# A change to a kernel

A Trainium2 kernel in raw Bass. Each change is traced through the code before it is run; then its result is given, and at the end why.

## The inputs

The reference program's inputs, by name, type and shape:

~~~text
x: float32 [2, 1024, 256]
cond_1024: float32 [2, 256]
L0_cond_ln1_w: float32 [256]
L0_cond_ln1_b: float32 [256]
L0_cond_ln2_w: float32 [256]
L0_cond_ln2_b: float32 [256]
L0_cond_wq: float32 [256, 256]
L0_cond_bq: float32 [256]
L0_cond_wk: float32 [256, 256]
L0_cond_bk: float32 [256]
L0_cond_wv: float32 [256, 256]
L0_cond_bv: float32 [256]
L0_cond_wo: float32 [256, 256]
L0_cond_bo: float32 [256]
L0_cond_wt_attn: float32 [256, 512]
L0_cond_bt_attn: float32 [512]
L0_cond_wt_ffn: float32 [256, 512]
L0_cond_bt_ffn: float32 [512]
L0_cond_w1: float32 [256, 1024]
L0_cond_b1: float32 [1024]
L0_cond_w2: float32 [1024, 256]
L0_cond_b2: float32 [256]
~~~

## The kernel

This version passes the check below. Parts that the changes do not touch are left out, as marked.

~~~python
from contextlib import ExitStack
import concourse.bass as bass
from concourse import mybir
F32 = mybir.dt.float32
F32R = mybir.dt.float32r
BF16 = mybir.dt.bfloat16
ACT = mybir.ActivationFunctionType
ALU = mybir.AluOpType
AX_X = mybir.AxisListType.X
P = 128
EPS = 1e-5
TERMS = [(0, 0), (0, 1), (1, 0), (0, 2), (2, 0), (1, 1)]
LN_W, LN_B, BT, COND, BQ, BK, B1, B2 = (0, 12), (2, 14), (4, 16), 8, 20, 22, 24, 32
NFIRST, NCOLS = 12, 34
def layer_program(nc, x, cond, ln1_w, ln1_b, ln2_w, ln2_b, wq, bq, wk, bk, wv, bv, wo, bo,
                  wt_attn, bt_attn, wt_ffn, bt_ffn, w1, b1, w2, b2, out):
    B, S, D = x.shape
    F = w1.shape[1]
    H = 16
    HD = D // H
    DC = D // P
    FC = F // P
    NT = B * S // P
    TB = S // P
    HG = 4
    NG = B * H // HG
    VW = HD + 1
    NTERM = len(TERMS)
    KS = NTERM * HD
    SLOTS = 3
    HS = S // 512
    STEPS = HS * TB
    TG = B * S // 512
    SCALE = float(HD) ** -0.5
# ... lines 35 to 37 left out
    with ExitStack() as ctx:
        def sb(name, shape, dt):
            return ctx.enter_context(nc.sbuf_tensor(name, shape, dt))
        def sem(name):
            return ctx.enter_context(nc.semaphore(name))
# ... lines 43 to 47 left out
        wv_sb = sb("wv_sb", [P, DC, D], F32)
        wo_sb = sb("wo_sb", [P, DC, D], F32)
        w1_sb = sb("w1_sb", [P, DC, F], F32)
        w2_sb = sb("w2_sb", [P, FC, D], F32)
        cols = sb("cols", [P, NCOLS], F32)
        bv_wide = sb("bv_wide", [P, B, H, VW], F32)
        bo_all = sb("bo_all", [P, D], F32)
        ident = sb("ident", [P, P], F32)
        ident_bf = sb("ident_bf", [P, P], BF16)
        t_mod = sb("t_mod", [P, 8, B], F32)
        mod_one = sb("mod_one", [P, 2, DC, B], F32)
        mod_mul = sb("mod_mul", [P, 2, DC, B], F32)
        mod_add = sb("mod_add", [P, 2, DC, B], F32)
        bn = sb("bn", [P, NT, 6], F32)
        mean_var = sb("mean_var", [P, NT, 2], F32)
        eps_col = sb("eps_col", [P, 1], F32)
        std = sb("std", [P, NT + 1], F32)
        rstd = sb("rstd", [P, NT], F32)
        rest = sb("rest", [P, 2, 512], F32)
        row_max = sb("row_max", [P, 2, TB], F32)
        neg_max = sb("neg_max", [P, 2, 2, TB], BF16)
        neg_max_t = sb("neg_max_t", [16, HG, P], BF16)
        rsum = sb("rsum", [P, 4 * HG], F32)
        with ExitStack() as first_use:
            def sb1(name, shape, dt):
                return first_use.enter_context(nc.sbuf_tensor(name, shape, dt))
            wt_sb = sb1("wt_sb", [P, 2, DC, 2 * D], F32)
            v_all = sb1("v_all", [P, NG, TB, HG * VW], F32)
            work = sb1("work", [P, 4096], F32)
            parts = sb1("parts", [P, 2 * 3, B * DC * S], BF16)
            stack = sb1("stack", [P, SLOTS * HG * 2, S], BF16)
        w1_low = sb("w1_low", [P, DC, F], F32R)
        w2_low = sb("w2_low", [P, FC, D], F32R)
        sb("unused_of_v_all", [P, 8 * D + NG * TB * HG * VW - 2 * DC * F], F32)
        HID_RING = 4
        hid_full = sb("hid_full", [P, HID_RING, 512], F32)
        mlp_out_t = sb("mlp_out_t", [P, DC, 512], F32)
        sb("unused_of_work", [P, 4096 - (HID_RING + DC) * 512], F32)
        w1_high = sb("w1_high", [P, DC, F], F32R)
        w2_high = sb("w2_high", [P, FC, D], F32R)
        attn_t = sb("attn_t", [P, 2, DC, 512], F32)
        xhat2 = sb("xhat2", [P, 2, 4, D], F32)
        xn2_high = sb("xn2_high", [P, DC, TG * 512], F32R)
        after_slot = {name: sb(name, [P, 8 * 512], F32R) for name in
                      sorted(("hid_high", "hid_low", "xn2_low"),
                             key=lambda n: (NG - 3 + ("xn2_low", "hid_high", "hid_low").index(n)) % SLOTS)}
        hid_high = after_slot["hid_high"][:, :].rearrange("p (f t) -> p f t", f=FC)
        hid_low = after_slot["hid_low"][:, :].rearrange("p (f t) -> p f t", f=FC)
        xn2_low = after_slot["xn2_low"][:, :].rearrange("p (c t) -> p c t", c=DC)
        first_rows, other_rows = rest[0:NFIRST, 0, 0:P], rest[0:NCOLS - NFIRST, 1, 0:P]
        out_t = rest[:, 0, :]
        xn_t = work[:, :].rearrange("p (c t) -> p c t", c=DC)
        probs = work[:, :].rearrange("p (a j q) -> p a j q", a=2, j=HG)
        xhat = attn_sb[:, :, :, :, :].rearrange("p n t o f -> p (n t o f)").rearrange("p (t d) -> p t d", d=D)
        attn_out = attn_sb[:, :, :, :, :]
        psum = ctx.enter_context(nc.psum_tensor("psum", [P, 8, 512], F32))
        ST_BANK, PV_BANK, MISC_BANK = 4, 6, 7
        first_rows_in, other_rows_in = sem("first_rows_in"), sem("other_rows_in")
        wt_in = [sem("wt_attn_in"), sem("wt_ffn_in")]
        x_in = [sem(f"x_in{tg}") for tg in range(TG)]
        wqk_in, wv_in, late_in = sem("wqk_in"), sem("wv_in"), sem("late_in")
        bv_wide_made, bv_in = sem("bv_wide_made"), sem("bv_in")
        ident_made, ones_made, v_ones_made = sem("ident_made"), sem("ones_made"), sem("v_ones_made")
        cols_psum, cols_ready = sem("cols_psum"), sem("cols_ready")
        mod_psum, mod_step = sem("mod_psum"), sem("mod_step")
        stats_step, var_ready, std_ready, rstd_ready = (
            sem("stats_step"), sem("var_ready"), sem("std_ready"), sem("rstd_ready"))
        xhat_ready, xn_ready = sem("xhat_ready"), sem("xn_ready")
        a_psum = sem("a_psum")
        high_ready, rest_ready, mid_ready, parts_ready = (
            sem("high_ready"), sem("rest_ready"), sem("mid_ready"), sem("parts_ready"))
        full_ready = sem("full_ready")
        v_ready = sem("v_ready")
        stack_in = [sem(f"stack_in{j}") for j in range(HG)]
        smax_psum, smax_read, neg_ready = sem("smax_psum"), sem("smax_read"), sem("neg_ready")
        row_max_done, neg_high = sem("row_max_done"), sem("neg_high")
        misc_psum = sem("misc_psum")
        neg_t_ready = sem("neg_t_ready")
        max_row_in = [sem(f"max_row_in{j}") for j in range(HG)]
        st_psum, probs_ready = sem("st_psum"), sem("probs_ready")
        pv_step = sem("pv_step")
        v_group_ready, out_t_ready = sem("v_group_ready"), sem("out_t_ready")
        rsum_ready, attn_ready = sem("rsum_ready"), sem("attn_ready")
        bo_added, w_high_made, w_split = sem("bo_added"), sem("w_high_made"), sem("w_split")
        c_psum = sem("c_psum")
        attn_t_ready, x1_ready = sem("attn_t_ready"), sem("x1_ready")
        stats2_step, var2_ready, std2_ready, rstd2_ready = (
            sem("stats2_step"), sem("var2_ready"), sem("std2_ready"), sem("rstd2_ready"))
        xhat2_ready, xn2_full_ready, xn2_high_ready, xn2_ready = (
            sem("xhat2_ready"), sem("xn2_full_ready"), sem("xn2_high_ready"), sem("xn2_ready"))
        hid_psum, hid_full_ready, hid_high_ready, hid_ready = (
            sem("hid_psum"), sem("hid_full_ready"), sem("hid_high_ready"), sem("hid_ready"))
        mlp_out_psum, mlp_out_t_ready = sem("mlp_out_psum"), sem("mlp_out_t_ready")
        out_psum, out_ready, out_stored = sem("out_psum"), sem("out_ready"), sem("out_stored")
        a_jobs = []
        for b in range(B):
            tgs = range(b * TG // B, (b + 1) * TG // B)
            a_jobs += [("T", b, tg, c) for tg in tgs for c in range(DC)]
            for c in range(DC):
                a_jobs += [(kind, b, tg, c) for tg in tgs for kind in "QK"]
            a_jobs += [("V", b, tg, pair) for tg in tgs for pair in range(2)]
        EARLY = (HG + 1) * TB - 2
        A_RING = 3
        JOBS_BEFORE = 11
        JOB_COST = {"T": 1, "Q": 4, "K": 4, "V": 4}
        def tiles_by(i):
            def cost(jobs):
                return sum(JOB_COST[job[0]] for job in jobs[JOBS_BEFORE:])
            return EARLY * cost(a_jobs[:i]) // cost(a_jobs[:-1])
        def early_tiles(i):
            return range(tiles_by(max(i - 1, 0)), tiles_by(i))
        a_index = {job: i for i, job in enumerate(a_jobs)}
        qk_jobs = [job for job in a_jobs if job[0] in "QK"]
        def jobs(*names):
            return [(name[0], int(name[1]), c) for name in names for c in range(2)]
        A_OF_GROUP_6 = [("A", 2, 0), ("A", 3, 0)]
        c_early = {0: jobs("A0"), 1: jobs("A1"), 2: [("O", 0, 0)], 3: [("O", 0, 1)], 4: [("O", 1, 0)],
                   5: [("O", 1, 1)], 7: A_OF_GROUP_6, 9: [("T", 0, 0)], 10: [("T", 0, 1)],
                   11: [("T", 1, 0)], 12: [("T", 1, 1)]}
        DEV2_STEP = 7
        HIDDEN_STEPS = {13: 0, 14: 1}
        c_middle_a, c_middle_o, c_late = [("A", 2, 1), ("A", 3, 1)], jobs("O2", "O3"), jobs("T2", "T3")
        c_order = [job for step in c_early for job in c_early[step]] + c_middle_a + c_middle_o + c_late
        c_index = {job: i for i, job in enumerate(c_order)}
        def c_bank(kind, tg, c):
            if (kind, tg, c) in A_OF_GROUP_6:
                return tg % 2
            if tg < 2:
                return c
            return (6 if kind == "T" or tg == 3 else 4) + c
        LAST_MAX_STEP = (NG - 1) * STEPS - 4
        def st_bank(tile):
            return (4, 5, 2, 3)[tile % HG] if tile // HG > LAST_MAX_STEP else ST_BANK + tile % 2
        def a_read(i):
            kind, b, tg, c = a_jobs[i]
            if kind == "T":
                return xn_ready, DC * tg + c + 1
            if kind == "V":
                return v_ready, 2 * (2 * tg + c + 1)
            return high_ready if b else rest_ready, qk_jobs.index(a_jobs[i]) + 1
        def c_read(kind, tg, c):
            done = {"A": attn_t_ready, "O": x1_ready, "T": xn2_full_ready}[kind]
            return done, [x for x in c_order if x[0] == kind].index((kind, tg, c)) + 1
        def c_before(job):
            return [x for x in c_order[:c_order.index(job)] if c_bank(*x) == c_bank(*job)][-1:]
        def token_slice(b, c, tg):
            at = (b * DC + c) * S + (tg % (TG // B)) * 512
            return slice(at, at + 512)
        def head_in_stack(slot, j, side, first, size):
            return bass.ds(slot + ((2 * j + side) * S + first), size)
        def slot_of(group):
            return (group % SLOTS) * (HG * 2 * S)
        def misc_use(group, j):
            return j + 1 if group == 0 else HG + 6 * (group - 1) + j + 1 + (j >= 2)
        stack_flat = stack[:, :, :].rearrange("p a t -> p (a t)")
        parts_flat = parts[:, :, :]
        def load_x(engine, tg):
            tiles = slice(4 * tg, 4 * tg + 4)
            engine.dma_start(x_sb[:, tiles, :], x_tiles[:, tiles, :]).then_inc(x_in[tg], 16)
        block = ctx.enter_context(nc.Block())
        @block.sync
        def _(sp):
            def load_rows(rows, at, vec, landed):
                r = vec.rearrange("(r k) -> r k", k=P)
                sp.dma_start(rows[at:at + r.shape[0], :], r).then_inc(landed, 16)
            for at, vec in ((LN_W[0], ln1_w), (LN_B[0], ln1_b), (BT[0], bt_attn)):
                load_rows(first_rows, at, vec, first_rows_in)
            for dst, src in ((wq_sb, wq), (wk_sb, wk)):
                sp.dma_start(dst[:, :, :], src.rearrange("(c k) n -> k c n", k=P)).then_inc(wqk_in, 16)
            for at, vec in ((LN_W[1], ln2_w), (LN_B[1], ln2_b), (BT[1], bt_ffn), (BQ, bq), (BK, bk), (B1, b1), (B2, b2)):
                load_rows(other_rows, at - NFIRST, vec, other_rows_in)
            load_x(sp, 2)
            load_x(sp, 3)
            sp.dma_start(wt_sb[:, 1, :, :], wt_ffn.rearrange("(c k) n -> k c n", k=P)).then_inc(wt_in[1], 16)
            sp.dma_start(wv_sb[:, :, :], wv.rearrange("(c k) n -> k c n", k=P)).then_inc(wv_in, 16)
            sp.wait_ge(bv_wide_made, 1)
            for b in range(B):
                sp.dma_start(bv_wide[:, b, :, 0:HD], bv.rearrange("(h d) -> h d", d=HD).partition_broadcast(P)).then_inc(bv_in, 16)
            for dst, src in ((wo_sb, wo), (w1_sb, w1), (w2_sb, w2)):
                sp.dma_start(dst[:, :, :], src.rearrange("(c k) n -> k c n", k=P)).then_inc(late_in, 16)
            for dst, src in ((bo_all, bo),):
                sp.dma_start(dst[:, :], src.partition_broadcast(P)).then_inc(late_in, 16)
            def load_head(group, pair, odd, j):
                p0 = 64 * odd + 16 * j
                slot = (group % SLOTS) * (HG * 2)
                for t, (a, b) in enumerate(TERMS):
                    src = parts_flat[p0:p0 + HD, a:4 + b:3 + b - a, bass.ds(pair * S, S)]
                    at = slot + 2 * j
                    sp.dma_start(stack[t * HD:(t + 1) * HD, bass.ds(at, 2), :], src).then_inc(stack_in[j], 16)
            def store_max(group, j):
                slot = slot_of(group)
                sp.wait_ge(neg_t_ready, 4 * group + j + 1)
                for part in range(2):
                    sp.dma_start(stack_flat[KS + part:KS + part + 1, head_in_stack(slot, j, 0, 0, S)],
                                 neg_max_t[part * TB:(part + 1) * TB, j, :]).then_inc(max_row_in[j], 16)
            sp.wait_ge(parts_ready, 4)
            for j in range(HG):
                load_head(0, 0, 0, j)
            for j in range(HG):
                sp.wait_ge(stack_in[j], 16 * NTERM)
                load_head(1, 0, 1, j)
                store_max(0, j)
            sp.wait_ge(parts_ready, len(qk_jobs))
            for group in range(2, NG):
                sp.wait_ge(st_psum, (group - 2) * (STEPS * HG) + 1)
# ... lines 253 to 256 left out
            for j in range(HG):
                store_max(NG - 1, j)
            with sp.Fori(0, TG) as tg:
                for pair in range(2):
                    sp.wait_ge(out_ready, 2 + tg * 2 + (pair + 1))
                    sp.dma_start(out_tiles[:, bass.ds(tg * 4 + 2 * pair, 2), :],
                                 x_sb[:, bass.ds(tg * 4 + 2 * pair, 2), :]).then_inc(out_stored, 16)
            sp.wait_ge(out_stored, 16 * 2 * TG)
        @block.gpsimd
        def _(pool):
# ... lines 267 to 280 left out
            def low_part(i):
                kind, b, tg, c = qk_jobs[i]
                side = 3 * (kind == "K")
                pool.wait_ge(mid_ready, i + 1)
                nc.gpsimd.tensor_tensor(parts[:, side + 2, token_slice(b, c, tg)], rest[:, i % 2, :],
                                        parts[:, side + 1, token_slice(b, c, tg)],
                                        ALU.subtract).then_inc(parts_ready, 1)
            def rest_part(i):
                kind, b, tg, c = qk_jobs[i]
                pool.wait_ge(full_ready, i - len(qk_jobs) // B + 1)
                pool.wait_ge(high_ready, i + 1)
                nc.gpsimd.tensor_tensor(rest[:, i % 2, :], rest[:, i % 2, :],
                                        parts[:, 3 * (kind == "K"), token_slice(b, c, tg)],
                                        ALU.subtract).then_inc(rest_ready, 1)
            first_of_1 = len(qk_jobs) // B
            for i in range(first_of_1):
                low_part(i)
            for i in range(first_of_1, len(qk_jobs)):
                rest_part(i)
                if i > first_of_1:
                    low_part(i - 1)
            low_part(len(qk_jobs) - 1)
            bv_groups = bv_wide[:, :, :, :].rearrange("p b h w -> p (b h w)").rearrange("p (n w) -> p n w", n=NG)
            def fill_v(group, half):
                chunks = slice(half * 4, half * 4 + 4)
                nc.gpsimd.tensor_tensor(
                    v_group[:, chunks, :, 0:VW],
                    v_all[:, bass.ds(group, 1), chunks, :].rearrange("p n k (j w) -> p (n k) j w", j=HG),
                    bv_groups[:, bass.ds(group, 1), :].rearrange("p n (j w) -> p n j w", j=HG).broadcast_to([P, 4, HG, VW]),
                    ALU.add).then_inc(v_group_ready, 1)
# ... lines 311 to 318 left out
            def refill_v(group):
                for half in range(2):
                    pool.wait_ge(pv_step, group * STEPS - (4 - 4 * half))
                    fill_v(group, half)
# ... lines 323 to 326 left out
            def split_weight(i, high, low, w):
                nc.gpsimd.tensor_copy(high[:, :, :], w[:, :, :]).then_inc(w_high_made, 1)
                pool.wait_ge(w_high_made, i + 1)
                nc.gpsimd.tensor_tensor(low[:, :, :], w[:, :, :], high[:, :, :], ALU.subtract).then_inc(w_split, 1)
# ... lines 331 to 335 left out
        def _(pe):
# ... lines 337 to 341 left out
            def modulation(which):
                pe.wait_ge(wt_in[which], 16)
                for f in range(4):
                    for c in range(DC):
                        last = nc.tensor.matmul(psum[:, 1 + which, f * B:(f + 1) * B],
                                                wt_sb[:, which, c, f * P:(f + 1) * P],
                                                cols[:, COND + c:COND + c + 3:2],
                                                start=(c == 0), stop=(c == DC - 1))
                last.then_inc(mod_psum, 1)
# ... lines 351 to 354 left out
            def scores_for_max(tile, slot, j, qc, half):
                if half == 0 and tile >= 2:
                    pe.wait_ge(smax_read, tile - 1)
                last = nc.tensor.matmul(
                    psum[:, 2 * (qc % 2) + half, :],
                    stack_flat[0:KS, head_in_stack(slot, j, 0, qc * P, P)],
                    stack_flat[0:KS, head_in_stack(slot, j, 1, half * 512, 512)],
                    start=True, stop=True)
                if half == 1:
                    last.then_inc(smax_psum, 1)
            def turn_max(head, j):
                if head:
                    pe.wait_ge(neg_t_ready, head)
                pe.wait_ge(neg_ready, head + 1)
                nc.tensor.transpose(psum[0:16, MISC_BANK, 0:64].bitcast(BF16),
                                    neg_max[:, j % 2, :, :].rearrange("p a t -> p (a t)"),
                                    ident_bf[:, :]).then_inc(misc_psum, 1)
# ... lines 372 to 385 left out
            def first_maxima(tile):
                head, qc = divmod(tile, TB)
                if qc == 0:
                    pe.wait_ge(stack_in[head % HG], 16 * NTERM * (head // HG + 1))
                for half in range(2):
                    scores_for_max(tile, slot_of(head // HG), head % HG, qc, half)
                if qc == 3 and head:
                    turn_max(head - 1, head - 1)
            pe.wait_ge(ident_made, 3)
            for i, (kind, b, tg, c) in enumerate(a_jobs):
                for tile in early_tiles(i):
                    if tile == 0:
# ... lines 398 to 426 left out
                last.then_inc(a_psum, 1)
            late_tiles = range(early_tiles(len(a_jobs) - 1).stop, (HG + 1) * TB)
            for i in range(len(a_jobs) - A_RING, len(a_jobs)):
                pe.wait_ge(*a_read(i))
            pe.wait_ge(ones_made, SLOTS)
# ... lines 432 to 461 left out
            def three_products(out, w, x, first, last):
                for i, (a, b) in enumerate(((0, 0), (0, 1), (1, 0))):
                    mm = nc.tensor.matmul(out, w[a], x[b], start=first and i == 0, stop=last and i == 2)
                return mm
            def hidden_chunk(tg, f):
                if f >= 4:
                    pe.wait_ge(hid_full_ready, tg * FC + (f - 3))
                tokens, hidden = bass.ds(tg * 512, 512), slice(f * P, (f + 1) * P)
                for k in range(DC):
                    last = three_products(psum[:, f % 4, :], (w1_high[:, k, hidden], w1_low[:, k, hidden]),
                                          (xn2_high[:, k, tokens], xn2_low[:, k, tokens]),
                                          k == 0, k == DC - 1)
                last.then_inc(hid_psum, 1)
            def mlp_output(tg, jobs_between=()):
                for f in range(FC):
                    if f == 2:
                        for job in jobs_between:
                            c_job(*job)
                    pe.wait_ge(hid_ready, tg * FC + (f + 1))
                    for c in range(DC):
                        feats = slice(c * P, (c + 1) * P)
                        last = three_products(psum[:, 4 + c, :], (w2_high[:, f, feats], w2_low[:, f, feats]),
                                              (hid_high[:, f, :], hid_low[:, f, :]), f == 0, f == FC - 1)
                        if f == FC - 1:
                            last.then_inc(mlp_out_psum, 1)
            def mlp_back(tg):
                pe.wait_ge(mlp_out_t_ready, (tg + 1) * DC)
                for pair in range(2):
                    pe.wait_ge(out_ready, tg * 2 + (pair + 1))
                    for t in range(2):
                        for c in range(DC):
                            at = (2 * pair + t) * P
                            last = nc.tensor.transpose(psum[:, 6 + pair, t * D + c * P:t * D + (c + 1) * P],
                                                       mlp_out_t[:, c, at:at + P], ident[:, :])
                    last.then_inc(out_psum, 1)
# ... lines 497 to 504 left out
                    def next_scores(j):
                        if last_of_group and not more:
                            return
                        if last_of_group:
                            pe.wait_ge(max_row_in[j], 32 * (group + 2))
                        scores_for_exp(next_slot if last_of_group else slot, (step + 1) % STEPS, j,
                                       (group * STEPS + step + 1) * HG + j)
                    def max_scores(tile, half):
                        if ahead < NG * HG:
                            scores_for_max(ahead * TB + qc + tile, slot_of(ahead_group), ahead_j, qc + tile, half)
# ... lines 515 to 551 left out
                        last.then_inc(misc_psum, 1)
                    if more:
                        continue
                    if step == 0:
                        pe.wait_ge(smax_read, NG * HG * TB)
                        pe.wait_ge(attn_ready, NG)
                        pe.wait_ge(late_in, 16 * 4)
                    for job in c_early.get(step, ()):
                        if job in A_OF_GROUP_6:
                            pe.wait_ge(attn_ready, 2 * (NG - 1))
                        c_job(*job)
                    if step in HIDDEN_STEPS:
                        pe.wait_ge(xn2_ready, DC * 2)
                        pe.wait_ge(w_split, 2)
                        pe.wait_ge(*c_read("T", 1, HIDDEN_STEPS[step]))
                        hidden_chunk(0, HIDDEN_STEPS[step])
            for group in range(NG):
                group_steps(group)
            hidden_chunk(0, 3)
            pe.wait_ge(attn_ready, 2 * NG)
            for job in c_middle_a + c_middle_o[:2]:
                c_job(*job)
            hidden_chunk(0, 4)
            for job in c_middle_o[2:]:
                c_job(*job)
            for f in range(5, FC):
                hidden_chunk(0, f)
            pe.wait_ge(x1_ready, 2 * 3)
            mlp_output(0, c_late)
            pe.wait_ge(xn2_ready, DC * TG)
            with pe.Fori(1, TG) as tg:
                for f in range(FC):
                    hidden_chunk(tg, f)
                    if f == 1:
                        mlp_back(tg - 1)
                pe.wait_ge(mlp_out_t_ready, tg * DC)
                mlp_output(tg)
            mlp_back(TG - 1)
        @block.scalar
        def _(act):
            load_x(act, 0)
            act.dma_start(first_rows[COND:COND + DC * B, :], cond.rearrange("b (c k) -> (b c) k", k=P)).then_inc(first_rows_in, 16)
            act.dma_start(wt_sb[:, 0, :, :], wt_attn.rearrange("(c k) n -> k c n", k=P)).then_inc(wt_in[0], 16)
            load_x(act, 1)
            def deviation(tg):
                act.wait_ge(var_ready, tg + 1)
                nc.scalar.activation(std[:, 4 * tg:4 * tg + 4], mean_var[:, 4 * tg:4 * tg + 4, 1],
                                     ACT.Sqrt, bias=eps_col[:, 0:1]).then_inc(std_ready, 1)
            def xn_out(tg, c, b):
                i = a_index[("T", b, tg, c)]
                act.wait_ge(a_psum, i + 1)
                nc.scalar.activation(xn_t[:, c, tg * 512:(tg + 1) * 512], psum[:, 4 + i % A_RING, :], ACT.Identity,
                                     bias=mod_add[:, 0, c, b:b + 1],
                                     scale=mod_mul[:, 0, c, b:b + 1]).then_inc(xn_ready, 1)
            def high_part(i):
                kind, b, tg, c = qk_jobs[i]
                at = a_index[qk_jobs[i]]
                act.wait_ge(a_psum, at + 1)
                if i == 0:
                    act.wait_ge(cols_ready, 2)
                col = (BQ if kind == "Q" else BK) + c
                if b:
                    act.wait_ge(parts_ready, i - 1)
                    nc.scalar.activation(rest[:, i % 2, :], psum[:, 4 + at % A_RING, :],
                                         ACT.Identity, bias=cols[:, col:col + 1]).then_inc(full_ready, 1)
                nc.scalar.activation(parts[:, 3 * (kind == "K"), token_slice(b, c, tg)], psum[:, 4 + at % A_RING, :],
                                     ACT.Identity, bias=cols[:, col:col + 1]).then_inc(high_ready, 1)
            def middle_part(i):
                kind, b, tg, c = qk_jobs[i]
                act.wait_ge(rest_ready, i + 1)
                nc.scalar.copy(parts[:, 3 * (kind == "K") + 1, token_slice(b, c, tg)],
                               rest[:, i % 2, :]).then_inc(mid_ready, 1)
            def v_out(b, tg, pair):
                at = a_index[("V", b, tg, pair)]
                act.wait_ge(a_psum, at + 1)
                if b == 0:
                    act.wait_ge(v_ones_made, 1)
                for t in range(2):
                    kc = (4 * tg + 2 * pair + t) % TB
                    dst = v_all[:, b * HG:(b + 1) * HG, kc, :].rearrange("p g (j w) -> p g j w", j=HG)
                    nc.scalar.copy(
                        dst[:, :, :, 0:HD],
                        psum[:, 4 + at % A_RING, t * D:(t + 1) * D].rearrange("p (g j d) -> p g j d", g=HG, j=HG)
                    ).then_inc(v_ready, 1)
            def turned_max(group, j):
                act.wait_ge(misc_psum, misc_use(group, j))
                if group:
                    act.wait_ge(max_row_in[j], 32 * group)
                nc.scalar.copy(neg_max_t[:, j, :], psum[0:16, MISC_BANK, 0:64].bitcast(BF16)).then_inc(neg_t_ready, 1)
            def first_turned(tile):
                if tile % TB == 3 and tile > TB:
                    turned_max(0, tile // TB - 1)
            deviation(0)
            deviation(1)
            act.wait_ge(mod_step, 5)
            for i, (kind, b, tg, c) in enumerate(a_jobs):
                for tile in early_tiles(i):
                    first_turned(tile)
                if kind == "T":
                    xn_out(tg, c, b)
                    if i == 3:
                        deviation(2)
                        deviation(3)
                if kind in "QK":
                    n = qk_jobs.index(a_jobs[i])
                    high_part(n)
                    if n % (len(qk_jobs) // B):
                        middle_part(n - 1)
                if kind == "V" and tg % (TG // B) == 0 and c == 0:
                    middle_part((b + 1) * len(qk_jobs) // B - 1)
                    if b:
                        nc.scalar.activation(std[:, NT:NT + 1], eps_col[:, 0:1], ACT.Exp)
                if kind == "V":
                    v_out(b, tg, c)
            for tile in range(early_tiles(len(a_jobs) - 1).stop, (HG + 1) * TB):
                first_turned(tile)
            def exponentials(tile):
                act.wait_ge(st_psum, tile + 1)
                nc.scalar.activation(probs[:, tile // HG % 2, tile % HG, :], psum[:, st_bank(tile), :], ACT.Exp,
                                     scale=SCALE).then_inc(probs_ready, 1)
            act.wait_ge(a_psum, len(a_jobs))
            def deviation2(b):
                act.wait_ge(var2_ready, 2 * b + 2)
                nc.scalar.activation(std[:, b * TB:(b + 1) * TB], mean_var[:, b * TB:(b + 1) * TB, 1],
                                     ACT.Sqrt, bias=eps_col[:, 0:1]).then_inc(std2_ready, 1)
            for j in range(HG):
                exponentials(j)
            for group in range(NG):
                more = group + 1 < NG
                for step in range(STEPS):
                    for j in range(HG):
                        if step + 1 < STEPS or more:
                            if j == 0 and (group or step):
                                act.wait_ge(pv_step, group * STEPS + step)
                            exponentials((group * STEPS + step + 1) * HG + j)
                        if j == 1 and step % 4 == 1 and more:
                            turned_max(group + 1, step // 4)
                        if j == 1 and step == DEV2_STEP and not more:
                            deviation2(0)
                        if step % TB == TB - 1 and j == 1:
                            half = step // TB
                            act.wait_ge(pv_step, group * STEPS + step + 1)
                            if group or half:
                                act.wait_ge(attn_ready, group * 2 + half)
                            nc.scalar.copy(out_t, psum[:, PV_BANK, :]).then_inc(out_t_ready, 1)
            def c_job(kind, tg, c):
                act.wait_ge(c_psum, c_index[kind, tg, c] + 1)
                src = psum[:, c_bank(kind, tg, c), :]
                if kind == "A":
                    nc.scalar.copy(attn_t[:, tg % 2, c, :], src).then_inc(attn_t_ready, 1)
                else:
                    act.wait_ge(xn2_ready, DC * tg + c - 1)
                    b = tg * B // TG
                    nc.scalar.activation(rest[:, c, :], src, ACT.Identity,
                                         bias=mod_add[:, 1, c, b:b + 1],
                                         scale=mod_mul[:, 1, c, b:b + 1]).then_inc(xn2_full_ready, 1)
            def hidden(tg, first=False, chunks=range(FC)):
                for f in chunks:
                    act.wait_ge(hid_psum, tg * FC + (f + 1))
                    if f >= HID_RING or not first:
                        act.wait_ge(hid_ready, tg * FC + (f + 1 - HID_RING))
                    nc.scalar.activation(hid_full[:, f % HID_RING, :], psum[:, f % 4, :], ACT.Gelu,
                                         bias=cols[:, B1 + f:B1 + f + 1]).then_inc(hid_full_ready, 1)
            def output(tg, first=False):
                for c in range(DC):
                    act.wait_ge(mlp_out_psum, tg * DC + (c + 1))
                    if c == 0 and not first:
                        act.wait_ge(out_psum, tg * 2)
                    nc.scalar.activation(mlp_out_t[:, c, :], psum[:, 4 + c, :], ACT.Identity,
                                         bias=cols[:, B2 + c:B2 + c + 1]).then_inc(mlp_out_t_ready, 1)
            hidden(0, True, range(0, 2))
            for job in c_middle_a:
                c_job(*job)
            hidden(0, True, range(2, 4))
            deviation2(1)
            hidden(0, True, range(4, FC))
            for job in c_late:
                c_job(*job)
            output(0, first=True)
            with act.Fori(1, TG) as tg:
                hidden(tg)
                output(tg)
        @block.vector
        def _(dve):
            nc.vector.memset(eps_col[:, :], EPS).then_inc(stats_step, 1)
            nc.vector.memset(rsum[:, :], 0.0).then_inc(out_ready, 2)
            def stats(tg):
                dve.wait_ge(x_in[tg], 16)
                for t in range(4 * tg, 4 * tg + 4):
                    nc.vector.bn_stats(bn[:, t, :], x_sb[:, t, :]).then_inc(stats_step, 1)
                dve.wait_ge(stats_step, 1 + 4 * (tg + 1))
                for t in range(4 * tg, 4 * tg + 4):
                    last = nc.vector.bn_aggr(mean_var[:, t, :], bn[:, t, :])
                last.then_inc(var_ready, 1)
            def normalise(tg):
                dve.wait_ge(std_ready, tg + 1)
                tiles = slice(4 * tg, 4 * tg + 4)
                nc.vector.reciprocal(rstd[:, tiles], std[:, tiles]).then_inc(rstd_ready, 1)
                dve.wait_ge(rstd_ready, tg + 1)
                for t in range(4 * tg, 4 * tg + 4):
                    nc.vector.tensor_scalar(xhat[:, t, :], x_sb[:, t, :], mean_var[:, t, 0:1],
                                            rstd[:, t:t + 1], ALU.subtract, ALU.mult).then_inc(xhat_ready, 1)
            t_mod_v = t_mod[:, :, :].rearrange("p (l s c) b -> p l s c b", l=2, s=2)
            def modulation(l):
                done = 5 * l
                dve.wait_ge(mod_psum, l + 1)
                dve.wait_ge(cols_ready, l + 1)
                nc.vector.tensor_tensor(t_mod[:, 4 * l:4 * l + 4, :],
                                        psum[:, 1 + l, 0:4 * B].rearrange("p (f b) -> p f b", b=B),
                                        cols[:, BT[l]:BT[l] + 4].unsqueeze(2).broadcast_to([P, 4, B]),
                                        ALU.add).then_inc(mod_step, 1)
                dve.wait_ge(mod_step, done + 1)
                nc.vector.tensor_scalar(mod_one[:, l, :, :], t_mod_v[:, l, 1, :, :], 1.0, None,
                                        ALU.add).then_inc(mod_step, 1)
                dve.wait_ge(mod_step, done + 2)
                for dst, at in ((mod_mul, LN_W[l]), (mod_add, LN_B[l])):
                    nc.vector.tensor_tensor(dst[:, l, :, :], mod_one[:, l, :, :],
                                            cols[:, at:at + DC].unsqueeze(2).broadcast_to([P, DC, B]),
                                            ALU.mult).then_inc(mod_step, 1)
                dve.wait_ge(mod_step, done + 4)
                nc.vector.tensor_tensor(mod_add[:, l, :, :], mod_add[:, l, :, :], t_mod_v[:, l, 0, :, :],
                                        ALU.add).then_inc(mod_step, 1)
            def columns(first, last, bank, n):
                dve.wait_ge(cols_psum, n)
                nc.vector.tensor_copy(cols[:, first:last], psum[:, bank, 0:last - first]).then_inc(cols_ready, 1)
            columns(0, NFIRST, 0, 1)
            stats(0)
            normalise(0)
            modulation(0)
            stats(1)
            normalise(1)
            columns(NFIRST, NCOLS, 3, 2)
            stats(2)
            stats(3)
            normalise(2)
            normalise(3)
            def rest_part(i):
                kind, b, tg, c = qk_jobs[i]
                at = a_index[qk_jobs[i]]
                dve.wait_ge(high_ready, i + 1)
                if i >= 2:
                    dve.wait_ge(parts_ready, i - 1)
                col = (BQ if kind == "Q" else BK) + c
                nc.vector.scalar_tensor_tensor(
                    out=rest[:, i % 2, :], in0=psum[:, 4 + at % A_RING, :], scalar=cols[:, col:col + 1],
                    in1=parts[:, 3 * (kind == "K"), token_slice(b, c, tg)],
                    op0=ALU.add, op1=ALU.subtract).then_inc(rest_ready, 1)
            def tile_max(tile, j, qc):
                dve.wait_ge(smax_psum, tile + 1)
                at = 2 * (qc % 2)
                nc.vector.reduce_max(row_max[:, j % 2, qc:qc + 1],
                                     psum[:, at:at + 2, :].rearrange("p a q -> p (a q)"), AX_X).then_inc(smax_read, 1)
            def negate(head, j):
                dve.wait_ge(smax_read, (head + 1) * TB)
                nc.vector.tensor_scalar(neg_max[:, j % 2, 0, :], row_max[:, j % 2, :], -1.0, None,
                                        ALU.mult).then_inc(neg_high, 1)
                dve.wait_ge(neg_high, head + 1)
                nc.vector.scalar_tensor_tensor(out=neg_max[:, j % 2, 1, :], in0=row_max[:, j % 2, :], scalar=-1.0,
                                               in1=neg_max[:, j % 2, 0, :], op0=ALU.mult,
                                               op1=ALU.subtract).then_inc(neg_ready, 1)
            def first_maxima(tile):
                head, qc = divmod(tile, TB)
                tile_max(tile, head % HG, qc)
                if qc == TB - 1:
                    negate(head, head % HG)
            for i, (kind, b, tg, c) in enumerate(a_jobs):
                for tile in early_tiles(i):
                    if tile == 0:
                        modulation(1)
                    first_maxima(tile)
                if kind in "QK" and b == 0:
                    rest_part(qk_jobs.index(a_jobs[i]))
            for tile in range(early_tiles(len(a_jobs) - 1).stop, (HG + 1) * TB):
                first_maxima(tile)
            def residual(tg):
                for pair in range(2):
                    dve.wait_ge(c_psum, c_index["O", tg, pair] + 1)
                    t = 4 * tg + 2 * pair
                    dve.wait_ge(bo_added, t + 2)
                    nc.vector.tensor_tensor(x_sb[:, t:t + 2, :], psum[:, c_bank("O", tg, pair), :].rearrange("p (t d) -> p t d", d=D),
                                            x_sb[:, t:t + 2, :], ALU.add).then_inc(x1_ready, 1)
                dve.wait_ge(x1_ready, 2 * tg + 2)
                for t in range(4 * tg, 4 * tg + 4):
                    nc.vector.bn_stats(bn[:, t, :], x_sb[:, t, :]).then_inc(stats2_step, 1)
                dve.wait_ge(stats2_step, 4 * tg + 4)
                for t in range(4 * tg, 4 * tg + 4):
                    last = nc.vector.bn_aggr(mean_var[:, t, :], bn[:, t, :])
                last.then_inc(var2_ready, 1)
            def normalise2(b):
                dve.wait_ge(std2_ready, b + 1)
                nc.vector.reciprocal(rstd[:, b * TB:(b + 1) * TB], std[:, b * TB:(b + 1) * TB]).then_inc(rstd2_ready, 1)
                dve.wait_ge(rstd2_ready, b + 1)
                for tg in range(2 * b, 2 * b + 2):
                    if tg >= 2:
                        dve.wait_ge(c_psum, c_index["T", tg - 2, DC - 1] + 1)
                    for t in range(4):
                        at = 4 * tg + t
                        nc.vector.tensor_scalar(xhat2[:, tg % 2, t, :], x_sb[:, at, :], mean_var[:, at, 0:1],
                                                rstd[:, at:at + 1], ALU.subtract, ALU.mult).then_inc(xhat2_ready, 1)
            def split_xn2(tg, c, buffer):
                n, tokens = DC * tg + c, slice(tg * 512, (tg + 1) * 512)
                dve.wait_ge(xn2_full_ready, n + 1)
                nc.vector.tensor_copy(xn2_high[:, c, tokens], rest[:, buffer, :]).then_inc(xn2_high_ready, 1)
                dve.wait_ge(xn2_high_ready, n + 1)
                nc.vector.tensor_tensor(xn2_low[:, c, tokens], rest[:, buffer, :], xn2_high[:, c, tokens],
                                        ALU.subtract).then_inc(xn2_ready, 1)
            def early_c_job(kind, tg, c):
                if kind == "O":
                    if c == 1:
                        residual(tg)
                    if c == 1 and tg == 1:
                        normalise2(0)
                    return
                dve.wait_ge(c_psum, c_index[kind, tg, c] + 1)
                src = psum[:, c_bank(kind, tg, c), :]
                if kind == "A":
                    nc.vector.tensor_copy(attn_t[:, tg % 2, c, :], src).then_inc(attn_t_ready, 1)
                else:
                    if DC * tg + c:
                        dve.wait_ge(xn2_ready, DC * tg + c)
                    nc.vector.tensor_scalar(rest[:, 1, :], src, mod_mul[:, 1, c, 0:1], mod_add[:, 1, c, 0:1],
                                            ALU.mult, ALU.add).then_inc(xn2_full_ready, 1)
                    split_xn2(tg, c, 1)
            for group in range(NG):
                for step in range(STEPS):
                    ahead = (group + 1) * HG + 1 + step // 4
                    qc = (2 * step) % TB
                    if ahead < NG * HG:
                        tile_max(ahead * TB + qc, ahead % HG, qc)
                        tile_max(ahead * TB + qc + 1, ahead % HG, qc + 1)
                        if step % 4 == 3:
                            negate(ahead, ahead % HG)
                    if step % TB == TB - 1:
                        half = step // TB
                        dve.wait_ge(misc_psum, misc_use(group + 1, 2 * half + 1) + 1 if group + 1 < NG
                                    else misc_use(NG, half))
                        sums = psum[:, MISC_BANK, :].rearrange("p (t j w) -> p t j w", t=4, j=HG)
                        rs = rsum[:, :].rearrange("p (t j) -> p t j", t=4)
                        nc.vector.reciprocal(rs, sums[:, :, :, HD]).then_inc(rsum_ready, 1)
                        dve.wait_ge(rsum_ready, group * 2 + half + 1)
                        dst = attn_out[:, group // 2, 4 * half:4 * half + 4, group % 2, :].rearrange(
                            "p t (j d) -> p t j d", j=HG)
                        nc.vector.tensor_tensor(dst, sums[:, :, :, 0:HD],
                                                rs.unsqueeze(3).broadcast_to([P, 4, HG, HD]),
                                                ALU.mult).then_inc(attn_ready, 1)
                    if group + 1 == NG:
                        for job in c_early.get(step, ()):
                            early_c_job(*job)
            def add_output(tg):
                for pair in range(2):
                    dve.wait_ge(out_psum, tg * 2 + (pair + 1))
                    rows_of = x_sb[:, bass.ds(tg * 4 + 2 * pair, 2), :]
                    nc.vector.tensor_tensor(rows_of, psum[:, 6 + pair, :].rearrange("p (t d) -> p t d", d=D),
                                            rows_of, ALU.add).then_inc(out_ready, 1)
            def split_hidden(tg, last_output=False, chunks=range(FC)):
                for f in chunks:
                    dve.wait_ge(hid_full_ready, tg * FC + (f + 1))
                    nc.vector.tensor_copy(hid_high[:, f, :], hid_full[:, f % HID_RING, :]).then_inc(hid_high_ready, 1)
                    dve.wait_ge(hid_high_ready, tg * FC + (f + 1))
                    nc.vector.tensor_tensor(hid_low[:, f, :], hid_full[:, f % HID_RING, :], hid_high[:, f, :],
                                            ALU.subtract).then_inc(hid_ready, 1)
                    if f == 3 and last_output:
                        add_output(tg - 1)
            split_hidden(0, chunks=range(0, 3))
            residual(2)
            split_hidden(0, chunks=range(3, 4))
            residual(3)
            normalise2(1)
            split_hidden(0, chunks=range(4, FC))
            for kind, tg, c in c_late:
                split_xn2(tg, c, c)
            with dve.Fori(1, TG) as tg:
                split_hidden(tg, last_output=True)
            add_output(TG - 1)
_INS = ["x", "cond_1024"] + ["L0_cond_" + n for n in (
    "ln1_w", "ln1_b", "ln2_w", "ln2_b", "wq", "bq", "wk", "bk", "wv", "bv", "wo", "bo",
    "wt_attn", "bt_attn", "wt_ffn", "bt_ffn", "w1", "b1", "w2", "b2")]
def kernel(**inputs):
# ... lines 930 to 934 left out
    for name in _INS:
        a = np.ascontiguousarray(inputs[name])
        arrays["in_" + name] = a
        args.append(nc.dram_tensor("in_" + name, a.shape, mybir.dt.from_np(a.dtype), kind="ExternalInput").ap())
    args.append(nc.dram_tensor("out_dram", arrays["in_x"].shape, F32, kind="ExternalOutput").ap())
# ... lines 940 to 943 left out
~~~

## The check

Each version is built for the chip and then run in the instruction-level simulator with its race detector on. The run must end, and the outputs must be finite and agree with the reference within bounds. A version can fail by a data race, a semaphore race, a deadlock, NaN or inf, wrong values, a read of memory that it has not written, or a refusal by the build. The simulator fills memory that was never written with NaN and refuses most reads of bytes that still belong to an earlier tile.

## Change 1, to the kernel above

~~~diff
--- before.py
+++ after.py
@@ -145,6 +145,8 @@
             a_jobs += [("T", b, tg, c) for tg in tgs for c in range(DC)]
             for c in range(DC):
                 a_jobs += [(kind, b, tg, c) for tg in tgs for kind in "QK"]
+            if b == 0:
+                a_jobs[DC:DC + 4] = a_jobs[2 * DC:2 * DC + 2] + a_jobs[DC:2 * DC]
             a_jobs += [("V", b, tg, pair) for tg in tgs for pair in range(2)]
         EARLY = (HG + 1) * TB - 2
         A_RING = 3
@@ -649,14 +651,13 @@
                     first_turned(tile)
                 if kind == "T":
                     xn_out(tg, c, b)
-                    if i == 3:
-                        deviation(2)
-                        deviation(3)
                 if kind in "QK":
                     n = qk_jobs.index(a_jobs[i])
                     high_part(n)
                     if n % (len(qk_jobs) // B):
                         middle_part(n - 1)
+                    if n in (2, 3):
+                        deviation(n)
                 if kind == "V" and tg % (TG // B) == 0 and c == 0:
                     middle_part((b + 1) * len(qk_jobs) // B - 1)
                     if b:
@@ -777,14 +778,10 @@
             columns(0, NFIRST, 0, 1)
             stats(0)
             normalise(0)
+            stats(1)
             modulation(0)
-            stats(1)
             normalise(1)
             columns(NFIRST, NCOLS, 3, 2)
-            stats(2)
-            stats(3)
-            normalise(2)
-            normalise(3)
             def rest_part(i):
                 kind, b, tg, c = qk_jobs[i]
                 at = a_index[qk_jobs[i]]
@@ -820,7 +817,12 @@
                         modulation(1)
                     first_maxima(tile)
                 if kind in "QK" and b == 0:
-                    rest_part(qk_jobs.index(a_jobs[i]))
+                    n = qk_jobs.index(a_jobs[i])
+                    rest_part(n)
+                    if n in (1, 2):
+                        stats(n + 1)
+                    if n in (3, 4):
+                        normalise(n - 1)
             for tile in range(early_tiles(len(a_jobs) - 1).stop, (HG + 1) * TB):
                 first_maxima(tile)
             def residual(tg):
~~~

### Trace

1. Hunks, in the diff's order.
- a_jobs: for b == 0 the slice `a_jobs[DC:DC + 4]` is permuted. It touches a_index, hence the bank `4 + i % A_RING` and the a_psum thresholds.
- ACT loop: deviation(2) and deviation(3) move from i == 3 to after the QK jobs n = 2 and n = 3. They touch std, var_ready and std_ready.
- DVE head: stats(1) moves ahead of modulation(0); stats(2), stats(3), normalise(2) and normalise(3) leave the head.
- DVE loop: stats(n+1) follows rest_part at n = 1, 2; normalise(n-1) follows rest_part at n = 3, 4. They touch bn, mean_var, rstd, xhat, var_ready, rstd_ready and xhat_ready.

2. Sizes. One 512-column bank holds two D-wide tiles, so D = 256 and DC = 2. The banks and loops fit TG = 4, B = 2, S = 1024, TB = 8. The old b = 0 list is T00 T01 T10 T11 Q00 K00 Q10 K10 Q01 K01 Q11 K11 and four V, written kind, tg, c. The right side is a_jobs[4:6] + a_jobs[2:4] = Q00 K00 T10 T11, four items into a four-item slice. The new list is T00 T01 Q00 K00 T10 T11 Q10 K10 Q01 K01 Q11 K11 and V. Nothing is lost or doubled, and V is appended after the permutation.

3. Does the order inside a kind change? T stays 00, 01, 10, 11, so a_read's `DC * tg + c + 1` still counts xn_out in issue order. qk_jobs stays Q00 K00 Q10 K10 Q01 K01 Q11 K11, so the indices in high_ready, rest_ready, mid_ready and parts_ready hold. `sp.wait_ge(parts_ready, 4)` still means the four c = 0 parts of batch 0.

4. Do the early score tiles shift? tiles_by costs only `jobs[JOBS_BEFORE:]`, from index 11. Job 11 is K11 before and after, and later jobs are unchanged. tiles_by(11) = 0, so tile 0 still falls at i = 12, after all eight batch-0 rest_part calls. modulation(1) keeps its place.

5. PSUM ring by hand. Job banks are: 0 T00 bank 4, 1 T01 bank 5, 2 Q00 bank 6, 3 K00 bank 4, 4 T10 bank 5, 5 T11 bank 6, 6 Q10 bank 4, 7 K10 bank 5, 8 Q01 bank 6. Readers use `4 + i % A_RING` or at from a_index, so they follow. The PE ring waits are in left-out lines; the printed tail waits a_read for the last A_RING jobs, which matches a wait on a_read(i - 3). With that, job 3 needs xn_ready 1, job 4 xn_ready 2, job 5 rest_ready 1, job 6 rest_ready 2 and job 7 xn_ready 3. For a QK bank rest_ready covers both readers, since rest_part does `dve.wait_ge(high_ready, i + 1)` first. The PSUM page of the Trainium skill has two engines on one bank and quadrant collide, even reading; that same wait keeps ACT and DVE apart on the Q or K bank.

6. Can DVE and ACT meet on a bank through the interleaving? While DVE reads Q00 in bank 6, ACT can read K00 in bank 4. T11 takes bank 6 only after rest_ready 1. No meeting.

7. Deadlock at the head. ACT runs deviation(0), deviation(1), then waits mod_step 5. DVE runs columns, stats(0), normalise(0) (std_ready 1), stats(1) giving var_ready 2, modulation(0) giving mod_step 5, then normalise(1) needing std_ready 2. deviation(1) needs only var_ready 2. stats(1) waits stats_step 9: the eps memset 1 plus eight bn_stats, all earlier on DVE. No cycle.

8. The new pressure: does T11, job 5, depend on itself? It needs rest_ready 1, hence high_part(0), which waits `act.wait_ge(cols_ready, 2)`. That comes from `columns(NFIRST, NCOLS, 3, 2)`, still before the DVE loop and after normalise(1), which needs std_ready 2 only. It also needs cols_psum 2 from PE; the place of that transpose is in left-out lines. No printed line puts it behind T11. ACT reaches high_part(0) after only T00 and T01, so it waits for no T10 result.

9. Middle trips on ACT and DVE.
- n = 1: ACT does high_part(1), then middle_part(0) on rest_ready 1. DVE does rest_part(1), then stats(2) on x_in[2], giving var_ready 3.
- T10, T11: xn_out on ACT. xhat for tg 1 is written before the DVE loop.
- n = 2: ACT does high_part(2), middle_part(1) on rest_ready 2, deviation(2) on var_ready 3. DVE's stats(2) waits on nothing that follows in ACT. rest_part(2) needs high_ready 3 and parts_ready 1; low_part(0) needs mid_ready 1, already given. stats(3) gives var_ready 4.
- n = 3: ACT does middle_part(2) on rest_ready 3, deviation(3) on var_ready 4. DVE rest_part(3) needs parts_ready 2, from mid_ready 2; normalise(2) needs std_ready 3 from n = 2.
- n = 4: ACT high_part(4) follows deviation(3). rest_part(4) needs parts_ready 3, from mid_ready 3 at ACT n = 3; normalise(3) needs std_ready 4, given.
- n = 7 is unchanged: middle_part(7) runs at V.
Each wait points to an earlier event.

10. Same-engine hazards on DVE. The vector page of the Trainium skill warns that DRAIN does not make a read-after-write safe. stats(2) keeps its wait on stats_step 13 and stats(3) on 17. normalise's mean_var reads follow std_ready, which needs var_ready from the last bn_aggr; rstd reads follow `rstd_ready`. Four-tile slices are disjoint, and DVE still calls tg 0, 1, 2, 3, so no count is met by another group's increments.

11. x_sb and xhat. Batch-1 T jobs start at index 16 and need normalise(2) and normalise(3), done at n = 4. PE jobs 0 to 15 need no batch-1 xhat. Pool's bo addition into x_sb is partly left out; its printed rest_part calls for b = 1 depend on full_ready, which depends on those T jobs and so on normalise.

12. The rows aliased into rest: rest_part(0) writes rest[:, 0], over first_rows, and rest_part(1) writes rest[:, 1], over other_rows. Both follow `columns(NFIRST, NCOLS, 3, 2)` on DVE, hence cols_psum 2. Batch-1 full writes by high_part wait parts_ready. Closed.

13. Are Q00's moving data ordered? xn_t[:, :, 0:512] comes from xn_out of T00, T01. In the old list Q00 at job 4 had the ring wait xn_ready 2, and Q10 at job 6 had xn_ready 4. At jobs 2 and 6 the ring no longer gives these: job 2 has no ring wait and job 6 waits rest_ready 2. The order therefore needs an explicit xn_ready wait in the left-out PE body. A wait stated by tg, such as DC * (tg + 1), would close it; one implied only by the ring would race. The printed lines do not decide, so this is the main open risk, together with any index-bound wait for wqk_in.

14. Operands: every moved call keeps its operands, engine and memory; no name is new and no space grows.

15. Weighing. Every printed chain closes, including the tight one rest_ready 1 to cols_ready 2 to normalise(1). The riskiest access is the PE read of xn_t by Q00 at job 2: on printed lines xn_ready exists and counts in the right order, but its PE wait is unseen. No failure follows from printed lines, so the forecast is a pass, with a data race on xn_t as the second possibility and a deadlock through an index-bound column transpose as the third.

Verdict before the run: it passes the check (chance of passing: 76 in 100).

### Result

The version passed the check.

## Why change 1 passed

A near version deadlocked:

~~~text
DeadlockException: Deadlock detected!
simulate(): machine quiescent with 24 timeline(s) still parked — deadlock:
  core 0 I-3988: parked on SemWait { wait: SyncWait { sync_type: semaphore, id: 121, ant_name: Some("var_ready"), wait_mode: sem_ge_imm, wait_value: Some(4), wait_reg: None }, receive_overhead_ns: 8 }
  core 0 I-461: parked on SemWait { wait: SyncWait { sync_type: semaphore, id: 129, ant_name: Some("mid_ready"), wait_mode: sem_ge_imm, wait_value: Some(2), wait_reg: None }, receive_overhead_ns: 35 }
[cut]
~~~

From that version to this one:

~~~diff
--- before.py
+++ after.py
@@ -652,7 +652,4 @@
                 if kind == "T":
                     xn_out(tg, c, b)
-                    if (b, tg, c) == (0, TG // B - 1, DC - 1):
-                        deviation(2)
-                        deviation(3)
                 if kind in "QK":
                     n = qk_jobs.index(a_jobs[i])
@@ -660,4 +657,6 @@
                     if n % (len(qk_jobs) // B):
                         middle_part(n - 1)
+                    if n in (2, 3):
+                        deviation(n)
                 if kind == "V" and tg % (TG // B) == 0 and c == 0:
                     middle_part((b + 1) * len(qk_jobs) // B - 1)
~~~

The easiest place to break is ACT's `deviation(3)`, whose first line waits `var_ready` 4. After the change that count comes from `stats(3)`, which DVE issues only after `rest_part(2)`. `rest_part(2)` starts with `dve.wait_ge(high_ready, i + 1)`, so it needs `high_ready` 3 from ACT's `high_part(2)`.

`if n in (2, 3): deviation(n)` sits after `high_part(n)`. At n = 3 ACT has already issued `high_part(2)` before it reaches `deviation(3)`, and `deviation(2)` needs only `var_ready` 3, given after `rest_part(1)`.

The near version called both deviations right after `xn_out` of T11, before `high_part(2)`. ACT then waited for `var_ready` 4, DVE for `high_ready` 3, and neither could move. The message shows `var_ready` parked at 4. The wait on `mid_ready` 2 fits Pool's `low_part(1)`, starved because `middle_part(1)` follows `high_part(2)`. DVE's own wait lies in the cut part, so that link is read from the code.

In the kernel before the change, `deviation(3)` at `i == 3` was safe because `stats(3)` stood in DVE's head, with no wait on `high_ready`.

The rule comes from the code: a wait must not precede, on its own engine, an increment that its producer needs. The pass settles nothing about the chip.

The trace in hindsight. The forecast was right. Step 9 decided it: it ran n = 1 to 4 and placed `deviation(2)` on `var_ready` 3 and `deviation(3)` on `var_ready` 4, after `high_part(2)`.



Steps 5, 6, 8 and 13 rested on left-out PE lines. The pass settles, for the simulator, the doubt in step 13 about Q00 reading `xn_t` at job 2 and the doubt in step 8 about the column transpose; which PE wait orders Q00 is still not printed.

To carry over. When work is interleaved into another engine's loop, place each wait on its results after the increments that this loop needs to reach that work, and trace every trip with semaphore values.
